# Rescheduling of the mixing-weight preparation, the spectral bind/unbind phase, the gate transposes and the expert weight splits across engines

A Trainium2 kernel in raw Bass, reviewed for correctness before it was run.

## The reference

~~~python
import numpy as np
import jax
import jax.numpy as jnp
def _softmax(x, axis=-1):
    return jax.nn.softmax(x, axis=axis)
def _gelu(x):
    return jax.nn.gelu(x, approximate=True)
def _silu(x):
    return jax.nn.silu(x)
def _sigmoid(x):
    return jax.nn.sigmoid(x)
def _layernorm(x, axis=-1, eps=1e-05):
    m = jnp.mean(x, axis=axis, keepdims=True)
    v = jnp.var(x, axis=axis, keepdims=True)
    return (x - m) / jnp.sqrt(v + eps)
def _scatter_add(tgt, idx, src, axis=0):
    return tgt.at[idx].add(src)
def _segment_sum(src, seg, n):
    return jax.ops.segment_sum(src, seg, n)
kernel_name = 'mk_perceiver_d1_seqx_r2_d69334'
def setup_inputs(seed: int=0):
    np.random.seed(seed)
    _w = jnp.asarray
    def _rec_inputs():
        import jax
        import jax.numpy as jnp
        _rk = jax.random.key(seed)
        x = -0.0002928 + 1 * jax.random.normal(jax.random.fold_in(_rk, 1), (32, 32, 512), jnp.float32)
        _lenS = 32 - jax.random.randint(jax.random.fold_in(_rk, 7), (32,), 0, max(1, 32 // 4) + 1, jnp.int32)
        _lenS2 = 257 - jax.random.randint(jax.random.fold_in(_rk, 8), (32,), 0, max(1, 257 // 4) + 1, jnp.int32)
        _ctx_1024P = jax.random.normal(jax.random.fold_in(_rk, 11), (32, 16, 512), jnp.float32)
        _ctx_1024c = jax.random.dirichlet(jax.random.fold_in(_rk, 511), 0.3 * jnp.ones((16,), jnp.float32), (32, 257))
        _ctx_1024t = jnp.einsum('bsk,bkd->bsd', _ctx_1024c, _ctx_1024P)
        _ctx_1024t = _ctx_1024t * jax.lax.rsqrt(jnp.mean(jnp.square(_ctx_1024t)) + 1e-12) * 0.953939
        ctx_1024 = -1.39393e-06 + 0.999914 * (_ctx_1024t + 0.3 * jax.random.normal(jax.random.fold_in(_rk, 611), (32, 257, 512), jnp.float32))
        _validS = jnp.arange(32)[None, :] < _lenS[:, None]
        _validS2 = jnp.arange(257)[None, :] < _lenS2[:, None]
        _causal = jnp.tril(jnp.ones((32, 32), dtype=bool))
        mask_1x1xSxS2_ik0 = jnp.where(jnp.broadcast_to(_validS2[0:1, None, None, :], (1, 1, 32, 257)), 0, 1).astype(jnp.int32)
        return (x, ctx_1024, mask_1x1xSxS2_ik0)
    x, ctx_1024, mask_1x1xSxS2_ik0 = _rec_inputs()
    def _L0_xattn_setup():
        import jax, jax.numpy as jnp
        import numpy as np
        B, S, D, H = (2, 1024, 512, 16)
        DK = D // H
        key = jax.random.key(seed)
        ks = jax.random.split(key, 12)
        std = 1.0 / np.sqrt(D)
        inp = {'query': jax.random.normal(ks[0], (B, S, D), jnp.float32), 'key': jax.random.normal(ks[1], (B, S, D), jnp.float32), 'value': jax.random.normal(ks[2], (B, S, D), jnp.float32), 'mask': jnp.tril(jnp.ones((S, S), jnp.int32))[None, None, :, :], 'Wq': jax.random.normal(ks[3], (D, D), jnp.float32) * std, 'bq': jax.random.normal(ks[4], (D,), jnp.float32) * std, 'Wk': jax.random.normal(ks[5], (D, D), jnp.float32) * std, 'bk': jax.random.normal(ks[6], (D,), jnp.float32) * std, 'Wv': jax.random.normal(ks[7], (D, D), jnp.float32) * std, 'bv': jax.random.normal(ks[8], (D,), jnp.float32) * std, 'Wo': jax.random.normal(ks[9], (D, D), jnp.float32) * std, 'bo': jax.random.normal(ks[10], (D,), jnp.float32) * std}
        return inp
    _L0_xattn_all = _L0_xattn_setup()
    _L0_xattn_in = {k: v for k, v in _L0_xattn_all.items() if k in ('Wq', 'bq', 'Wk', 'bk', 'Wv', 'bv', 'Wo', 'bo')}
    del _L0_xattn_all
    def _L0_attn_setup():
        import jax, jax.numpy as jnp
        import numpy as np
        D = 512
        def _bind(a, b):
            return jnp.fft.irfft(jnp.fft.rfft(a, axis=-1) * jnp.fft.rfft(b, axis=-1), n=a.shape[-1], axis=-1)
        def _unbind(s, q):
            return jnp.fft.irfft(jnp.fft.rfft(s, axis=-1) * jnp.conj(jnp.fft.rfft(q, axis=-1)), n=q.shape[-1], axis=-1)
        key = jax.random.key(seed)
        ks = jax.random.split(key, 7)
        scale = 1.0 / np.sqrt(D)
        x = jax.random.normal(ks[0], (4, 2048, D), dtype=jnp.float32)
        Wq = jax.random.normal(ks[1], (D, D), dtype=jnp.float32) * scale
        Wk = jax.random.normal(ks[2], (D, D), dtype=jnp.float32) * scale
        Wv = jax.random.normal(ks[3], (D, D), dtype=jnp.float32) * scale
        bq = jnp.zeros((D,), jnp.float32)
        bk = jnp.zeros((D,), jnp.float32)
        bv = jnp.zeros((D,), jnp.float32)
        return {'x': x, 'Wq': Wq, 'bq': bq, 'Wk': Wk, 'bk': bk, 'Wv': Wv, 'bv': bv}
    _L0_attn_all = _L0_attn_setup()
    _L0_attn_in = {k: v for k, v in _L0_attn_all.items() if k in ('Wq', 'bq', 'Wk', 'bk', 'Wv', 'bv')}
    del _L0_attn_all
    def _L0_ffn_setup():
        import jax, jax.numpy as jnp
        import numpy as np
        D = 512
        H = 2048
        E = 8
        B, N = (2, 1024)
        key = jax.random.key(seed)
        ks = jax.random.split(key, 5)
        x = jax.random.normal(ks[0], (B, N, D), dtype=jnp.float32)
        W1 = jax.random.normal(ks[1], (E, D, H), dtype=jnp.float32) / np.sqrt(D)
        W2 = jax.random.normal(ks[2], (E, H, D), dtype=jnp.float32) / np.sqrt(H)
        Wg = jax.random.normal(ks[3], (D, E), dtype=jnp.float32) / np.sqrt(D)
        bg = jax.random.normal(ks[4], (E,), dtype=jnp.float32) * 0.01
        return {'x': x, 'W1': W1, 'W2': W2, 'Wg': Wg, 'bg': bg}
    _L0_ffn_all = _L0_ffn_setup()
    _L0_ffn_in = {k: v for k, v in _L0_ffn_all.items() if k in ('W1', 'W2', 'Wg', 'bg')}
    del _L0_ffn_all
    return {'x': x, 'ctx_1024': ctx_1024, 'mask_1x1xSxS2_ik0': mask_1x1xSxS2_ik0, 'L0_xattn_Wq': _L0_xattn_in['Wq'], 'L0_xattn_bq': _L0_xattn_in['bq'], 'L0_xattn_Wk': _L0_xattn_in['Wk'], 'L0_xattn_bk': _L0_xattn_in['bk'], 'L0_xattn_Wv': _L0_xattn_in['Wv'], 'L0_xattn_bv': _L0_xattn_in['bv'], 'L0_xattn_Wo': _L0_xattn_in['Wo'], 'L0_xattn_bo': _L0_xattn_in['bo'], 'L0_attn_Wq': _L0_attn_in['Wq'], 'L0_attn_bq': _L0_attn_in['bq'], 'L0_attn_Wk': _L0_attn_in['Wk'], 'L0_attn_bk': _L0_attn_in['bk'], 'L0_attn_Wv': _L0_attn_in['Wv'], 'L0_attn_bv': _L0_attn_in['bv'], 'L0_ffn_W1': _L0_ffn_in['W1'], 'L0_ffn_W2': _L0_ffn_in['W2'], 'L0_ffn_Wg': _L0_ffn_in['Wg'], 'L0_ffn_bg': _L0_ffn_in['bg']}
def reference(x, ctx_1024, mask_1x1xSxS2_ik0, L0_xattn_Wq, L0_xattn_bq, L0_xattn_Wk, L0_xattn_bk, L0_xattn_Wv, L0_xattn_bv, L0_xattn_Wo, L0_xattn_bo, L0_attn_Wq, L0_attn_bq, L0_attn_Wk, L0_attn_bk, L0_attn_Wv, L0_attn_bv, L0_ffn_W1, L0_ffn_W2, L0_ffn_Wg, L0_ffn_bg):
    import jax
    import jax.numpy as jnp
    def _L0_xattn_ref(query, key, value, mask, Wq, bq, Wk, bk, Wv, bv, Wo, bo):
        import jax, jax.numpy as jnp
        import numpy as np
        B, S, D, H = (2, 1024, 512, 16)
        DK = D // H
        b = query.shape[0]
        Q = query @ Wq.T + bq
        K = key @ Wk.T + bk
        V = value @ Wv.T + bv
        Q = Q.reshape(b, -1, H, DK).transpose(0, 2, 1, 3)
        K = K.reshape(b, -1, H, DK).transpose(0, 2, 1, 3)
        V = V.reshape(b, -1, H, DK).transpose(0, 2, 1, 3)
        scores = jnp.einsum('bhqd,bhkd->bhqk', Q, K) / jnp.sqrt(jnp.float32(DK))
        scores = jnp.where(mask == 0, -jnp.inf, scores)
        weights = jax.nn.softmax(scores, axis=-1)
        attn = jnp.einsum('bhqk,bhkd->bhqd', weights, V)
        attn = attn.transpose(0, 2, 1, 3).reshape(b, -1, D)
        return attn @ Wo.T + bo
    def _L0_attn_ref(x, Wq, bq, Wk, bk, Wv, bv):
        import jax, jax.numpy as jnp
        import numpy as np
        D = 512
        def _bind(a, b):
            return jnp.fft.irfft(jnp.fft.rfft(a, axis=-1) * jnp.fft.rfft(b, axis=-1), n=a.shape[-1], axis=-1)
        def _unbind(s, q):
            return jnp.fft.irfft(jnp.fft.rfft(s, axis=-1) * jnp.conj(jnp.fft.rfft(q, axis=-1)), n=q.shape[-1], axis=-1)
        q = jnp.einsum('bsd,de->bse', x, Wq) + bq
        k = jnp.einsum('bsd,de->bse', x, Wk) + bk
        v = jnp.einsum('bsd,de->bse', x, Wv) + bv
        x_k = _bind(k, v)
        s = jnp.sum(x_k, axis=1, keepdims=True)
        out = _unbind(s, q)
        return out
    def _L0_ffn_ref(x, W1, W2, Wg, bg):
        import jax, jax.numpy as jnp
        import numpy as np
        D = 512
        H = 2048
        E = 8
        B, N = (2, 1024)
        b, n, d = x.shape
        e = Wg.shape[1]
        xf = x.reshape(b * n, d)
        logits = xf @ Wg + bg
        one_hot = jax.nn.one_hot(jnp.argmax(logits, axis=-1), e, dtype=x.dtype)
        h = jax.nn.gelu(jnp.einsum('td,edh->eth', xf, W1), approximate=True)
        y = jnp.einsum('eth,ehd->etd', h, W2)
        out = jnp.einsum('etd,te->td', y, one_hot)
        return out.reshape(b, n, d)
    x = x + _L0_xattn_ref(_layernorm(x, axis=-1), ctx_1024, ctx_1024, mask_1x1xSxS2_ik0, L0_xattn_Wq, L0_xattn_bq, L0_xattn_Wk, L0_xattn_bk, L0_xattn_Wv, L0_xattn_bv, L0_xattn_Wo, L0_xattn_bo)
    x = x + _L0_attn_ref(_layernorm(x, axis=-1), L0_attn_Wq, L0_attn_bq, L0_attn_Wk, L0_attn_bk, L0_attn_Wv, L0_attn_bv)
    x = x + _L0_ffn_ref(_layernorm(x, axis=-1), L0_ffn_W1, L0_ffn_W2, L0_ffn_Wg, L0_ffn_bg)
    return x
_drawn_inputs = setup_inputs
def setup_inputs(seed=0):
    import zlib
    import numpy as np
    out = dict(_drawn_inputs(seed))
    spreads = {'L0_attn_bq': (0.0, 0.1), 'L0_attn_bk': (0.0, 0.1), 'L0_attn_bv': (0.0, 0.1)}
    factors = {'L0_xattn_bk': 64.0,
     'L0_ffn_W1': 57.772,
     'L0_ffn_W2': 48.014,
     'L0_ffn_Wg': 51.044,
     'L0_ffn_bg': 64.0}
    for name, (base, spread) in spreads.items():
        noise = np.random.default_rng([zlib.crc32(name.encode()), seed]).standard_normal(out[name].shape)
        drawn = base * np.exp(spread * noise) if base else spread * noise
        out[name] = jnp.asarray(drawn.astype(out[name].dtype))
    for name, factor in factors.items():
        out[name] = (out[name] * factor).astype(out[name].dtype)
    return out
~~~

## The kernel before

This version passed the check below.

Parts that the change does not touch are left out, as marked.

~~~python
from contextlib import ExitStack
from itertools import count
import concourse.bass as bass
from concourse import mybir
F32 = mybir.dt.float32
F16 = mybir.dt.float16
I32 = mybir.dt.int32
U32 = mybir.dt.uint32
ALU = mybir.AluOpType
ACT = mybir.ActivationFunctionType
AX_X = mybir.AxisListType.X
P = 128
B, S, D = 32, 32, 512
L = 257
H = 16
DK = D // H
KC = D // P
HC = P // DK
T = B * S
NT = T // P
PB = 2
STEPS = B // PB
BIAS_TILES = {3: (0, 1), 6: (2, 3), 9: (4, 5), 10: (6, 7)}
SUM_STEPS = {1: 0, 4: 1, 7: 2}
HALF_SUM_STEPS = {2: 0, 5: 1, 8: 2}
LAST_ROWS = 4 * PB * (D // P)
LM = 256
PAIRS = PB * KC
P_BLOCKS = 2 * KC * LM // P + 1
E, FF = 8, 2048
FC = FF // P
CAP = 160
CB = CAP - P
ROUNDS = -(-T // CAP)
PIECES = 8
NF = D // 2
HT = NT // 2
EPS = 1e-5
SX = 2.0 ** 8
SW = 2.0 ** 12
SK = 2.0 ** 6
SP_ = 2.0 ** 12
SF = 2.0 ** 8
SG = 2.0 ** 6
S2 = 2.0 ** 7
SH = 2.0 ** 3
NEG = -1e30
ISD = 1.0 / (float(DK) ** 0.5)
def perceiver_block(nc, i, out):
    ctx = ExitStack()
    with ctx:
        def sem(name):
            return ctx.enter_context(nc.semaphore(name))
        KB = 1024
        arena = ctx.enter_context(nc.sbuf_tensor("arena", [P, 204 * KB // 4], F32))
        banks = [ctx.enter_context(nc.psum_tensor(f"bank{n}", [P, 512], F32)) for n in range(8)]
        BA, BB, BC, BD, BE, BF, BG, BH = banks
        PROJ_BANKS = (BA, BB, BE)
        SCORE_BANKS = (BC, BD, BF, BH)
        HALF = P // 2
        TR_BANKS = (BE, BF, BG, BH)
        FOLD_BANKS = (BC, BA, BD, BB)
        H_BANKS = (BA, BB, BE, BF)
        FIRST_BANKS = (BG, BH, BA, BB)
# ... lines 65 to 176 left out
        W_HALF = 4 * KB
# ... lines 178 to 202 left out
        PW = KC * 512
        PIECE = 8 * KB
# ... lines 205 to 238 left out
        wo_ps x1_done fold_ps fold_hi fold_free wt_sums wt_halves wt_rows ab_split abias_ps abias_done wt_hi wt_lo spec_ps spec_done
        products unbound irfft_ps x2_done chain_dve chain_pool pool_waits
        gate_landed l2_shift l2_normal x2_stored l2_stored x_rows_landed own_done xt_ps ids_ps wg_split l2_hi l2_lo lt_ps lt_done logits_ps onehot_done rank_ps count_ps routed
        e_landed0 e_landed1 e_landed2 e_landed3 e_landed4 e_landed5 e_landed6 e_landed7 e_hi e_lo perm_done first_ps xs_done h_ps gelu_done h_hi h_lo
# ... lines 243 to 358 left out
        def _(pool):
# ... lines 360 to 414 left out
            def attention_rows(m):
# ... lines 416 to 420 left out
                last.then_inc(s["att_copied"], 1)
            def step(st, nxt=True):
                last_values(st)
                if not is_first(st):
                    attention_rows(st - 1)
                last_keys(st, 0)
                if nxt:
                    queries_of(st + 1)
                last_keys(st, 1)
            queries_of(0)
            step(0)
            step(1)
            with pool.Fori(1, STEPS // 2 - 1) as k:
                for par in range(2):
                    step(k * 2 + par)
            step(STEPS - 2)
            step(STEPS - 1, nxt=False)
            attention_rows(STEPS - 1)
            def l2_lo(t):
                pool.wait_ge(s["l2_hi"], t + 1)
                g.tensor_tensor(l2_tile(1, t), l2_f[:, t, :], l2_tile(0, t), ALU.subtract).then_inc(s["l2_lo"], 1)
            for n in range(2, 5):
                power(n)
            for t in LN_GROUPS[4]:
                l2_lo(t)
            power(5)
            l2_lo(LN_GROUPS[5][0])
            l2_lo(LN_GROUPS[5][1])
            power(6)
            out_rows = out.rearrange("b q d -> (b q) d")
            def scatter(n, e):
                for part in range(2):
                    pool.wait_ge(s["y_out" if part else "y_head"], n + 1)
                    pool.sem_inc(s["pool_waits"], 1)
                    g.indirect_dma_start(out=out_rows, out_offset=bass.IndirectOffsetOnAxis(
                                             ap=ids[part][:, e, 1:2].bitcast(U32), axis=0),
                                         in_=y_rows[part], in_offset=None, bounds_check=T - 1, oob_is_err=False
                                         ).then_inc(s["scattered"], 16)
            def gather_tokens(e):
                for part in range(2):
                    g.indirect_dma_start(out=x_rows[part], out_offset=None, in_=i["l2_dram"],
                                         in_offset=bass.IndirectOffsetOnAxis(ap=ids[part][:, e, 0:1].bitcast(U32), axis=0)
                                         ).then_inc(s["x_rows_landed"], 16)
            def expert(n, e):
# ... lines 465 to 472 left out
                for part in range(2):
                    g.indirect_dma_start(out=x2_rows[part], out_offset=None, in_=i["x2_dram"],
                                         in_offset=bass.IndirectOffsetOnAxis(ap=ids[part][:, e, 0:1].bitcast(U32), axis=0)
                                         ).then_inc(s["rows_landed"], 16)
# ... lines 477 to 495 left out
        def _(act):
# ... lines 497 to 526 left out
                if n == 5:
                    weight_hi(wo, wo_stage, "wo_landed")
                if n == 6:
                    act.wait_ge(s["ctx_landed0"], 16)
                    hi(ctx_hl[0][0], ctx_stage[0], SX).then_inc(s["split_hi"], 1)
            act.wait_ge(s["last_ps"], 1)
            hi(klast[0], BE[:, 0:KC * B].rearrange("p (c b) -> p c b", c=KC), SK / (SX * SW)).then_inc(s["last_hi"], 1)
            act.wait_ge(s["last_ps"], 2)
            hi(vlast[0], BF[0:B, :], 1.0 / SW).then_inc(s["last_hi"], 1)
            def mixing_weights_hi(k, n):
                if n == 0:
                    act.wait_ge(s["wt_halves"], 2 * k + 2)
                    a.activation(wt_sum[0:1, 1], wt_b[k][0:1, 0], ACT.Copy)
                    a.activation(wt_sum[0:1, 0], wt_b[k][0:1, 1], ACT.Copy).then_inc(s["wt_rows"], 1)
                    act.wait_ge(s["wt_rows"], k + 1)
                else:
                    act.wait_ge(s["wt_lo"], 2 * k + 1)
                hi(wt[k][n][0], (wt_a[k], wt_sum)[n], SW).then_inc(s["wt_hi"], 1)
            def fold_hi(n):
                act.wait_ge(s["fold_ps"], n + 1)
                hi(wf[n // KC][0][:, n % KC, :], FOLD_BANKS[n % 4][:], SF / (SW * SW)).then_inc(s["fold_hi"], 1)
            def step(st, par, landed, cur=True, prev=True, nxt=True, mixing=None):
                n0 = st * 8
                def k_hi(c):
                    if cur:
                        act.wait_ge(s["proj_ps"], n0 + c + 1)
                        hi(kT[0][:, c, :, 0:LM], proj_bank(c)[:].rearrange("p (b x) -> p b x", b=PB),
                           SK / (SX * SW)).then_inc(s["proj_hi"], 1)
                    else:
                        fold_hi(2 * c)
                        fold_hi(2 * c + 1)
# ... lines 558 to 573 left out
                def attention_hi():
                    act.wait_ge(s["pv_ps"], st * 2)
                    hi(att_st[0], pv_rows, 1.0 / SP_).then_inc(s["pv_hi"], 1)
                if prev:
                    p_hi(st - 1, 1)
                k_hi(0)
                k_hi(1)
                if nxt:
                    act.wait_ge(s[f"ctx_landed{1 - par}"], landed)
                    hi(ctx_hl[1 - par][0], ctx_stage[1 - par], SX).then_inc(s["split_hi"], 1)
                k_hi(2)
                k_hi(3)
                if mixing is not None:
                    mixing_weights_hi(*mixing)
                if prev and cur:
                    act.wait_ge(s["att_copied"], from_zero(st - 1))
                    attention_hi()
                v_hi(0)
                if cur:
                    exp(st, 0)
                v_hi(1)
                if cur:
                    p_hi(st, 0)
                v_hi(2)
                if cur:
                    exp(st, 1)
                v_hi(3)
                if not cur:
                    act.wait_ge(s["att_copied"], st - 1)
                    attention_hi()
            step(0, 0, 16, prev=False)
            for st in range(1, STEPS - 1):
                step(st, st % 2, (st + 1) // 2 * 16 + 16, mixing=mixing_of(st))
            step(STEPS - 1, 1, 0, nxt=False)
            step(STEPS, 0, 0, cur=False, nxt=False)
            act.wait_ge(s["abias_ps"], 1)
            hi(dft_bias, BG[:, 0:KC * 4].rearrange("p (c m) -> p c m", c=KC), 1.0 / (SW * SW)).then_inc(s["abias_done"], 1)
            def piece_hi(n, k):
                at = piece_stage(n, k)
                act.wait_ge(s[f"e_landed{at}"], piece_landed(n, k))
# ... lines 614 to 622 left out
            def gate_transpose_out(t):
                act.wait_ge(s["lt_ps"], t + 1)
                a.activation(l2T[:, t].rearrange("p h c x -> p (h c x)"), (BG, BH)[t % 2][:].bitcast(F16), ACT.Copy
                             ).then_inc(s["lt_done"], 1)
            for n, (m, c, half) in enumerate(SPEC_ORDER):
                if n == 6:
                    tokens_hi(ln1T_tile, NT, 1)
                act.wait_ge(s["spec_ps"], n + 1)
                a.activation(spec[m][half][:, c, :], (BC, BD)[n % 2][:], ACT.Identity,
                             bias=dft_bias[:, c, m:m + 1], scale=1.0 / (SX * SF)).then_inc(s["spec_done"], 1)
                if n in EARLY_PIECES:
                    piece_hi(0, EARLY_PIECES.index(n))
# ... lines 635 to 637 left out
                if n == 20:
                    for t in range(HT):
                        l2_split(t)
            act.wait_ge(s["unbound"], 2)
            for t in range(HT):
                gate_transpose_out(t)
            act.wait_ge(s["l2_shift"], 1)
            for t in LN_GROUPS[5]:
                a.activation(l2_f[:, t, :], x_tok[:, t, :], ACT.Identity, bias=shift[:, t:t + 1],
                             scale=rstd[:, t:t + 1]).then_inc(s["l2_normal"], 1)
                l2_split(t)
            act.wait_ge(s["unbound"], 4)
            gate_transpose_out(HT)
            l2_split(HT + 2)
# ... lines 652 to 655 left out
            for k in range(4, PIECES - 1):
                piece_hi(0, k)
            def expert(n, prev=True, nxt=True):
                for k in range(FC // 2):
                    act.wait_ge(s["h_ps"], n * 8 + k + 1)
# ... lines 661 to 691 left out
        def _(dve):
# ... lines 693 to 726 left out
            dve.wait_ge(s["consts_landed"], 16 * (6 + HC))
            v.tensor_scalar(bq_scaled, bq_col, SX, None, ALU.mult).then_inc(s["bq_done"], 1)
            tokens_lo(lnT_tile, 0, range(HT))
            token_stats(1)
            v.tensor_scalar(mask_bias, mask_int, 0.0, NEG, ALU.is_equal, ALU.mult)
            k_bias = [kT[n][:, :, :, L] for n in range(2)]
            bk_all = bk_col.unsqueeze(2).broadcast_to((P, KC, PB))
            v.tensor_scalar(k_bias[0], bk_all, SK, None, ALU.mult).then_inc(s["chain_dve"], 1)
            dve.wait_ge(s["chain_dve"], next(chain))
            lo(k_bias[1], bk_all, SK, k_bias[0])
# ... lines 737 to 747 left out
            bv_all = bv_col.unsqueeze(2).broadcast_to((P, KC, P))
            v.tensor_scalar(bv_bc[0], bv_all, SW, None, ALU.mult).then_inc(s["chain_dve"], 1)
            dve.wait_ge(s["chain_dve"], next(chain))
            lo(bv_bc[1], bv_all, SW, bv_bc[0])
# ... lines 752 to 779 left out
            def weight_sums(k):
                dve.wait_ge(s[f"wt_landed{k}"], 16)
                v.tensor_tensor(wt_sum, wt_a[k], wt_b[k], ALU.add).then_inc(s["wt_sums"], 1)
                dve.wait_ge(s["wt_sums"], 2 * k + 1)
                v.tensor_tensor(wt_b[k], wt_a[k], wt_b[k], ALU.subtract).then_inc(s["wt_sums"], 1)
            def weight_half_sums(k):
                dve.wait_ge(s["wt_sums"], 2 * k + 2)
# ... lines 787 to 791 left out
            def mixing_weights_lo(k, n):
                dve.wait_ge(s["wt_hi"], 2 * k + n + 1)
                lo(wt[k][n][1], (wt_a[k], wt_sum)[n], SW, wt[k][n][0]).then_inc(s["wt_lo"], 1)
            def fold_lo(n):
                dve.wait_ge(s["fold_hi"], n + 1)
                lo(wf[n // KC][1][:, n % KC, :], FOLD_BANKS[n % 4][:], SF / (SW * SW), wf[n // KC][0][:, n % KC, :]
                   ).then_inc(s["fold_free"], 1)
            def step(st, par, cur=True, prev=True, nxt=True, mixing=None):
                n0 = st * 8
                def k_lo(c):
# ... lines 802 to 805 left out
                    else:
                        fold_lo(2 * c)
                        fold_lo(2 * c + 1)
                def v_lo(t):
                    if cur:
                        dve.wait_ge(s["proj_hi"], n0 + 5 + t)
# ... lines 812 to 827 left out
                def reciprocals(m, b):
                    js = slice(b * KC, b * KC + KC)
                    dve.wait_ge(s["exp_done"], m * 8 + 4 + 4 * b)
                    v.tensor_scalar(sums_scaled[:, js], score_sums[:, js], 1.0 / SP_, None, ALU.mult
                                    ).then_inc(s["sums_sc"], 1)
                    dve.wait_ge(s["sums_sc"], m * 2 + 1 + b)
# ... lines 834 to 840 left out
                def attention_lo():
                    dve.wait_ge(s["pv_hi"], st)
                    lo(att_st[1], pv_rows, 1.0 / SP_, att_st[0]).then_inc(s["pv_free"], 2)
                if not cur:
                    p_lo(st - 1, 1)
                k_lo(0)
                if prev and cur:
                    p_lo(st - 1, 1)
                k_lo(1)
                k_lo(2)
                if not prev:
                    k_lo(3)
                if nxt:
                    dve.wait_ge(s["split_hi"], st + 2)
                    lo(ctx_hl[1 - par][1], ctx_stage[1 - par], SX, ctx_hl[1 - par][0]).then_inc(s["split_lo"], 1)
                if prev:
                    k_lo(3)
                if mixing is not None:
                    mixing_weights_lo(*mixing)
                if prev and cur:
                    attention_lo()
                if not prev:
                    v_lo(0)
                if cur:
                    if prev:
                        dve.wait_ge(s["last_f32"], st * 2)
                    else:
                        dve.wait_ge(s["vlast_stored"], 32)
                    for j in range(KC):
                        scores(j)
                    maxima(0)
                if prev:
                    v_lo(0)
                if cur:
                    reciprocals(st, 0)
                v_lo(1)
                if cur:
                    for j in range(KC, PAIRS):
                        scores(j)
                    maxima(1)
                v_lo(2)
                if cur:
                    p_lo(st, 0)
                    reciprocals(st, 1)
                v_lo(3)
                if not cur:
                    attention_lo()
            step(0, 0, prev=False)
            for st in range(1, STEPS - 1):
                step(st, st % 2, mixing=mixing_of(st))
                if st in SUM_STEPS:
                    weight_sums(SUM_STEPS[st])
                if st in HALF_SUM_STEPS:
                    weight_half_sums(HALF_SUM_STEPS[st])
                for n in BIAS_TILES.get(st, ()):
                    add_bias(n)
            step(STEPS - 1, 1, nxt=False)
            step(STEPS, 0, cur=False, nxt=False)
            def x1(t):
                dve.wait_ge(s["wo_ps"], t + 1)
# ... lines 901 to 917 left out
            dve.wait_ge(s["chain_dve"], next(chain))
            variances(LN_GROUPS[3])
            normalise(3, xhat1)
            def piece_lo(n, k):
                dve.wait_ge(s["e_hi"], n * 8 + k + 1)
                lo(w_hl[k][1], e_stage[piece_stage(n, k)], SG if k < 4 else S2, w_hl[k][0]).then_inc(s["e_lo"], 1)
            rr, ii, ri, ir = (bind_sums[:, n] for n in range(4))
            a1, a2, b2 = (lhs_bind[:, n] for n in range(3))
            def bind(half, parity):
                bs = slice(half * (B // 2), (half + 1) * (B // 2))
                k_, v_ = (spec[m][half][:, 2 * parity:2 * parity + 2] for m in (1, 2))
                by_batch = prod.rearrange("p r (b q) -> p r b q", q=S)
                done = (half * 2 + parity) * 6
                dve.wait_ge(s["spec_done"], half * 12 + parity * 6 + 4)
                v.tensor_tensor(prod, k_, v_, ALU.mult).then_inc(s["products"], 1)
                dve.wait_ge(s["products"], done + 1)
                v.reduce_sum(bind_sums[:, 0:2, parity, bs], by_batch, AX_X).then_inc(s["products"], 1)
                dve.wait_ge(s["products"], done + 2)
                v.tensor_tensor(prod[:, 0], k_[:, 0], v_[:, 1], ALU.mult)
                v.tensor_tensor(prod[:, 1], k_[:, 1], v_[:, 0], ALU.mult).then_inc(s["products"], 1)
                dve.wait_ge(s["products"], done + 3)
                v.reduce_sum(bind_sums[:, 2:4, parity, bs], by_batch, AX_X).then_inc(s["products"], 1)
                dve.wait_ge(s["products"], done + 4)
                at = (slice(None), parity, bs)
                v.tensor_tensor(a1[at], rr[at], ii[at], ALU.subtract)
                v.tensor_tensor(a2[at], ri[at], ir[at], ALU.add)
                last = v.tensor_tensor(b2[at], ii[at], rr[at], ALU.subtract)
                if parity == 0:
                    last.then_inc(s["chain_dve"], 1)
                    dve.wait_ge(s["chain_dve"], next(chain))
                    at = (slice(0, 1), 0, bs)
                    v.tensor_copy(a1[at], rr[at])
                    v.tensor_copy(b2[at], ii[at])
                    last = v.memset(a2[at], 0.0)
                last.then_inc(s["chain_dve"], 1)
                dve.wait_ge(s["chain_dve"], next(chain))
            def unbind(half, parity):
                bs = slice(half * (B // 2), (half + 1) * (B // 2))
                def over_tokens(z):
                    return z[:, parity, bs].unsqueeze(2).broadcast_to((P, B // 2, S))
                def part(m, r):
                    return spec[m][half][:, 2 * parity + r].rearrange("p (b q) -> p b q", q=S)
                n = half * 2 + parity
                dve.wait_ge(s["spec_done"], half * 12 + parity * 6 + 6)
                for r, (c0, c1) in enumerate(((a1, a2), (a2, b2))):
                    v.tensor_tensor(part(1, r), part(0, 0), over_tokens(c0), ALU.mult)
                    v.tensor_tensor(prod[:, r].rearrange("p (b q) -> p b q", q=S), part(0, 1), over_tokens(c1), ALU.mult
                                    ).then_inc(s["products"], 1)
                for r in range(2):
                    dve.wait_ge(s["products"], 6 * n + 5 + r)
                    last = v.tensor_tensor(part(1, r), part(1, r), prod[:, r].rearrange("p (b q) -> p b q", q=S), ALU.add)
                last.then_inc(s["unbound"], 1)
                dve.wait_ge(s["unbound"], n + 1)
            def x2(t):
                bank = (BA, BB, BE, BF)[t % 4]
                even, odd = bank[:, 0:NF], bank[:, NF:D]
                both = x_tok[:, t, :].rearrange("p (h n) -> p h n", h=2)
                dve.wait_ge(s["irfft_ps"], t + 1)
                v.tensor_tensor(both, both, even.unsqueeze(1).broadcast_to((P, 2, NF)), ALU.add
                                ).then_inc(s["chain_dve"], 1)
                dve.wait_ge(s["chain_dve"], next(chain))
                v.tensor_tensor(both[:, 0], both[:, 0], odd, ALU.add)
# ... lines 980 to 982 left out
            def l2_lo(t):
                dve.wait_ge(s["l2_hi"], t + 1)
                v.tensor_tensor(l2_tile(1, t), l2_f[:, t, :], l2_tile(0, t), ALU.subtract).then_inc(s["l2_lo"], 1)
            piece_lo(0, 0)
            bind(0, 0)
            tokens_lo(ln1T_tile, NT, range(HT, NT))
            unbind(0, 0)
            piece_lo(0, 1)
            bind(0, 1)
            unbind(0, 1)
            piece_lo(0, 2)
            bind(1, 0)
            unbind(1, 0)
            for t in range(HT):
                last = x2(t)
            last.then_inc(s["chain_dve"], 1)
            dve.wait_ge(s["chain_dve"], next(chain))
            variances(LN_GROUPS[4], SX ** -2)
            dve.wait_ge(s["wg_split"], 1)
            lo(wg_hl[1], wg_stage, SG, wg_hl[0]).then_inc(s["wg_split"], 1)
            normalise(4, l2_f)
            bind(1, 1)
            unbind(1, 1)
            for n, (t, u) in ((5, LN_GROUPS[5]), (6, LN_GROUPS[6])):
                x2(t)
                x2(u).then_inc(s["chain_dve"], 1)
                dve.wait_ge(s["chain_dve"], next(chain))
                variances((t, u), SX ** -2)
                if n == 5:
                    dve.wait_ge(s["ln_rstd"], n + 1)
                    v.scalar_tensor_tensor(shift[:, t:u + 1], mean_var[:, t:u + 1, 0], -1.0, rstd[:, t:u + 1],
                                           ALU.mult, ALU.mult).then_inc(s["l2_shift"], 1)
            normalise(6, l2_f)
            dve.wait_ge(s["l2_lo"], HT + 2)
            for t in LN_GROUPS[6]:
                l2_lo(t)
            piece_lo(0, 3)
            def by_tile(z):
                return z.unsqueeze(1).broadcast_to((P, NT, E))
# ... lines 1022 to 1072 left out
                v.tensor_tensor(y_rows[0], BE[:], x2_rows[0], ALU.add).then_inc(s["y_head"], 1)
                v.tensor_tensor(y_rows[1], BF[0:CB, :], x2_rows[1], ALU.add).then_inc(s["y_out"], 1)
            def expert(n, prev=True, nxt=True, first=False):
                for k in range(FC // 2):
                    dve.wait_ge(s["h_hi"], n * 8 + k + 1)
                    v.scalar_tensor_tensor(hid_hl[1][:, 2 * k:2 * k + 2, :], hid_f[k % 4], SH,
                                           hid_hl[0][:, 2 * k:2 * k + 2, :], ALU.mult, ALU.subtract
                                           ).then_inc(s["h_lo"], 1)
                    if first and k == 2:
                        take_ids(0)
                    if k == 1:
                        piece_lo(n, PIECES - 1)
                    elif nxt and k % 2:
                        piece_lo(n + 1, k // 2 - 1)
                if nxt:
                    piece_lo(n + 1, 3)
                if prev:
                    rows_out(n - 1)
                if nxt:
                    gathered(n + 1)
                    for k in range(4, PIECES - 1):
                        piece_lo(n + 1, k)
            def round_(r, first):
                if first:
                    slots(slot_of[:, :, 0])
                    dve.wait_ge(s["count_ps"], 1)
                    v.reduce_max(most, BE[:, 0:E], AX_X).then_inc(s["chain_dve"], 1)
                    dve.wait_ge(s["chain_dve"], next(chain))
                    v.tensor_scalar(more_rounds, most, float(CAP), None, ALU.is_gt).then_inc(s["routed"], 1)
                    piece_lo(0, 4)
                    first_gathered(0)
                    first_gathered(1)
                    piece_lo(0, 5)
                    first_gathered(2)
                    first_gathered(3)
                    slots(own_rank)
                    piece_lo(0, 6)
                else:
                    slots(own_rank)
                    take_ids(r)
                    for k in range(PIECES - 1):
                        piece_lo(r * E, k)
                    gathered(r * E)
                expert(r * E, prev=False, first=first)
                with dve.Fori(1, E - 1) as e:
                    expert(r * E + e)
                expert(r * E + (E - 1), nxt=False)
                rows_out(r * E + (E - 1))
            round_(0, True)
            dve.wait_ge(s["routed"], 1)
            with dve.If(dve.value_load(more_rounds[0:1, 0:1], min_val=0, max_val=1) > 0):
                with dve.Fori(1, ROUNDS) as r:
                    v.tensor_scalar(own_rank, own_rank, -float(CAP), None, ALU.add).then_inc(s["ranks_moved"], 1)
                    dve.wait_ge(s["scattered"], r * (32 * E))
                    dve.wait_ge(s["ranks_moved"], r)
                    round_(r, False)
        @block.tensor
        def _(pe):
# ... lines 1131 to 1145 left out
            def queries(ns):
                for n in ns:
                    half, c = divmod(n, KC)
                    pe.wait_ge(s["q_f32"], from_zero(n - 1))
                    split_product((BC, BD)[n % 2][:], wq, lnT,
                                  lambda k: (slice(None), k, slice(c * P, (c + 1) * P)),
                                  lambda k: (slice(None), k, slice(half * D, (half + 1) * D))).then_inc(s["q_ps"], 1)
            pe.wait_ge(s["ident_landed"], 16)
            transpose_tokens(0, xhat0, 0)
# ... lines 1155 to 1179 left out
            split_product(BF[0:B, :], ctxl, wv, lambda k: (slice(None), k, slice(None)),
                          lambda k: (slice(None), k, slice(None))).then_inc(s["last_ps"], 1)
            pe.wait_ge(s["w_lo"], 4)
            split_product(BG[:], bv_bc, wo, lambda k: (slice(None), k, slice(None)),
                          lambda k: (slice(None), k, slice(None))).then_inc(s["bias_ps"], 1)
            def fold(n):
                mm, c = divmod(n, KC)
# ... lines 1187 to 1200 left out
            def context_chunk(st, z, k):
                if isinstance(st, int):
                    return ctx_hl[st % 2][z][:, k, :]
                return ctx_all[:, bass.ds(st % 2 * 2 + z, 1), k, :].rearrange("p a x -> p (a x)")
            def step(st, cur=True, prev=True):
                n0 = st * 8
                if cur:
# ... lines 1208 to 1290 left out
            for t in range(NT):
# ... lines 1292 to 1296 left out
                split_product((BE, BF, BA, BB)[t % 4][:], attT, wo,
                              lambda k: (slice(None), k, slice(t * P, (t + 1) * P)),
                              lambda k: (slice(None), k, slice(None))).then_inc(s["wo_ps"], 1)
                if t == NT - 2:
                    pe.wait_ge(s["abias_done"], 1)
# ... lines 1302 to 1304 left out
            pe.wait_ge(s["tr_free"], NT + HT)
            def spectra(ns):
                for n in ns:
                    mm, c, half = SPEC_ORDER[n]
                    pe.wait_ge(s["spec_done"], from_zero(n - 1))
                    split_product((BC, BD)[n % 2][:], wf[mm], ln1T[half],
                                  lambda k: (slice(None), k, slice(c * P, (c + 1) * P)),
                                  lambda k: (slice(None), k, slice(None))).then_inc(s["spec_ps"], 1)
            def back(t, parity):
                pe.wait_ge(s["x2_done"], from_zero(t - 3))
                pe.wait_ge(s["unbound"], 2 * (t // HT) + parity + 1)
                return product((BA, BB, BE, BF)[t % 4][:, parity * NF:(parity + 1) * NF],
                               [(spec[1][t // HT][:, c, t % HT * P:(t % HT + 1) * P], idft[:, c, :])
                                for c in (2 * parity, 2 * parity + 1)])
            def gate_transpose(t):
                pe.wait_ge(s["l2_lo"], t + 1)
                pe.wait_ge(s["lt_done"], from_zero(t - 1))
# ... lines 1322 to 1324 left out
                        slot = n * KC + c
                        last = m.transpose(bank[:, slot * P:(slot + 1) * P], l2_tile(n, t)[:, c * P:(c + 1) * P], ident16)
                last.then_inc(s["lt_ps"], 1)
            def gate(t):
                pe.wait_ge(s["lt_done"], t + 1)
                return product(BC[:, t * E:(t + 1) * E],
                               [(l2T[:, t, u, c, :], wg_hl[z][:, c, :]) for c in range(KC)
                                for u, z in ((0, 0), (0, 1), (1, 0))])
            spectra(range(6))
            transpose_tokens(NT, xhat1, 1)
            spectra(range(6, 12))
            pe.wait_ge(s["tr_free"], 2 * NT)
            spectra(range(12, 18))
            pe.wait_ge(s["idft_landed"], 16)
            for t in range(HT):
                for parity in range(2):
                    last = back(t, parity)
                last.then_inc(s["irfft_ps"], 1)
            spectra(range(18, 24))
            for t in range(HT):
                gate_transpose(t)
            for t in range(HT, NT):
                back(t, 0)
            for t in range(HT, NT):
                back(t, 1).then_inc(s["irfft_ps"], 1)
            pe.wait_ge(s["wg_split"], 2)
            pe.wait_ge(s["spec_done"], 24)
            for t in range(HT):
                gate(t)
            gate_transpose(HT)
            gate_transpose(HT + 1)
            gate_transpose(HT + 2)
            gate(HT)
            gate_transpose(HT + 3)
            for t in range(HT + 1, NT):
                last = gate(t)
            last.then_inc(s["logits_ps"], 1)
            pe.wait_ge(s["onehot_done"], 1)
# ... lines 1363 to 1392 left out
            def rows(n):
# ... lines 1394 to 1398 left out
                last.then_inc(s["yt_ps"], 1)
            def expert(n, prev=True, nxt=True, first=False):
                pe.wait_ge(s["xs_done"], n * 2 + 2)
                for k in range(FC // 2):
# ... lines 1403 to 1412 left out
                    last.then_inc(s["h_ps"], 1)
                    if first and k == 1:
                        slot_ids(0)
                for c in range(KC):
# ... lines 1417 to 1419 left out
                    for f in range(FC):
                        if c == 0 and f % 2 == 0:
                            pe.wait_ge(s["h_lo"], n * 8 + f // 2 + 1)
                        for u, z in ((0, 0), (0, 1), (1, 0)):
                            last = m.matmul((BC, BD)[c % 2][:, 0:CAP], w[u][:, f, :], hid_hl[z][:, f, :],
                                            start=(f == 0 and u + z == 0), stop=(f == FC - 1 and u == 1))
                    last.then_inc(s["y_ps"], 1)
                    if c == 0 and prev:
                        pe.wait_ge(s["gelu_done"], n * 8 + 8)
                        rows(n - 1)
                    if nxt and c == (1 if first else 0):
                        token_transposes(n + 1)
            def round_(r, first=False):
                if first:
                    first_gather()
                else:
                    slot_ids(r)
                    token_transposes(r * E)
                expert(r * E, prev=False, first=first)
                with pe.Fori(1, E - 1) as e:
                    expert(r * E + e)
                expert(r * E + (E - 1), nxt=False)
                rows(r * E + (E - 1))
            round_(0, True)
            with pe.If(pe.value_load(more_rounds[0:1, 0:1], min_val=0, max_val=1) > 0):
                with pe.Fori(1, ROUNDS) as r:
                    round_(r)
SPEC_ORDER = [(m, 2 * a + r, h) for h in range(2) for a in range(2) for m in (1, 2, 0) for r in range(2)]
EARLY_PIECES = (1, 7, 13, 19)
LN_GROUPS = [range(HT), range(HT, NT)] * 2 + [range(HT), range(HT, HT + 2), range(HT + 2, NT)]
def host_constants():
    import numpy as np
    n = np.arange(D)
    f = np.concatenate([np.arange(0, NF, 2), np.arange(1, NF, 2)])
    ang = 2 * np.pi * ((n[:, None] * f[None, :]) % D) / D
    h = NF // 2
    fwd = np.concatenate([np.cos(ang)[:, :h], -np.sin(ang)[:, :h], np.cos(ang)[:, h:], -np.sin(ang)[:, h:]], 1)
    fwd[:, h] = np.where(n % 2, -1.0, 1.0)
    inv = fwd.T * (2.0 / D)
    inv[0] /= 2
# ... lines 1460 to 1463 left out
    def chunks(a):
        return np.ascontiguousarray(a.reshape(KC, P, -1).swapaxes(0, 1))
    e, g = np.arange(P)[:, None], np.arange(h)[None, :]
    even, odd = 2 * np.pi * ((2 * e * np.arange(h + 1)) % D) / D, 2 * np.pi * ((e * (2 * g + 1)) % D) / D
    half = np.stack([np.concatenate([np.cos(even), -np.sin(even[:, 1:h])], 1),
# ... lines 1469 to 1475 left out
    return {
# ... lines 1477 to 1482 left out
        "own_head": np.tile(np.repeat(np.eye(2, dtype=np.float32), DK, 0), (2, 1)),
        "slot_iota": np.tile(np.arange(1, CAP + 1, dtype=np.float32), (P, 1)),
        "tri16": np.triu(np.ones((P, P), np.float16), 1),
        "ones16": np.ones((P, P), np.float16),
        "rank_order": np.tile(np.arange(E, 0, -1, dtype=np.float32), (P, 1)),
        "tok_ids": np.stack([np.arange(T), np.arange(T) - 2 * T], 1).reshape(NT, P, 2).swapaxes(0, 1).astype(np.float16),
        "id_offset": np.tile(np.array([0, 2 * T], np.float32), (P, 1)),
        "diag": np.tile(np.eye(PAIRS, dtype=np.float32), (LAST_ROWS // PAIRS, 1)),
# ... lines 1491 to 1521 left out
def kernel(**inputs):
# ... lines 1523 to 1527 left out
    i = {n: nc.dram_tensor(f"in_{n}", a.shape, mybir.dt.from_np(a.dtype), kind="ExternalInput").ap()
         for n, a in arrays.items()}
    i["vlast_dram"] = nc.dram_tensor("vlast_dram", (2, B, D), F16, kind="Internal").ap()
    i["l2_dram"] = nc.dram_tensor("l2_dram", (T, 2 * D), F16, kind="Internal").ap()
    i["x2_dram"] = nc.dram_tensor("x2_dram", (T, D), F32, kind="Internal").ap()
    out = nc.dram_tensor("out", (B, S, D), F32, kind="ExternalOutput").ap()
# ... lines 1534 to 1537 left out
~~~

## The change

The change shortens stalls on the critical engines without altering the arithmetic. The key and value spectra of the second token half are computed before its query spectra, so both binds can run before either unbind. The first four gate transposes move behind the inverse transforms, and the Pool low-part subtractions move behind the last unbind. The two one-row mixing-weight copies on the scalar engine move to the end of their step, with their completion wait moved to the next mixing step. The first step's value split and the expert piece splits are reordered on the vector engine.

~~~diff
--- before.py
+++ after.py
@@ -440,8 +440,9 @@
                 pool.wait_ge(s["l2_hi"], t + 1)
                 g.tensor_tensor(l2_tile(1, t), l2_f[:, t, :], l2_tile(0, t), ALU.subtract).then_inc(s["l2_lo"], 1)
             for n in range(2, 5):
                 power(n)
+            pool.wait_ge(s["unbound"], 4)
             for t in LN_GROUPS[4]:
                 l2_lo(t)
             power(5)
             l2_lo(LN_GROUPS[5][0])
@@ -535,14 +536,15 @@
             hi(vlast[0], BF[0:B, :], 1.0 / SW).then_inc(s["last_hi"], 1)
             def mixing_weights_hi(k, n):
                 if n == 0:
                     act.wait_ge(s["wt_halves"], 2 * k + 2)
-                    a.activation(wt_sum[0:1, 1], wt_b[k][0:1, 0], ACT.Copy)
-                    a.activation(wt_sum[0:1, 0], wt_b[k][0:1, 1], ACT.Copy).then_inc(s["wt_rows"], 1)
-                    act.wait_ge(s["wt_rows"], k + 1)
                 else:
                     act.wait_ge(s["wt_lo"], 2 * k + 1)
+                    act.wait_ge(s["wt_rows"], k + 1)
                 hi(wt[k][n][0], (wt_a[k], wt_sum)[n], SW).then_inc(s["wt_hi"], 1)
+            def mixing_weights_rows(k):
+                a.activation(wt_sum[0:1, 1], wt_b[k][0:1, 0], ACT.Copy)
+                a.activation(wt_sum[0:1, 0], wt_b[k][0:1, 1], ACT.Copy).then_inc(s["wt_rows"], 1)
             def fold_hi(n):
                 act.wait_ge(s["fold_ps"], n + 1)
                 hi(wf[n // KC][0][:, n % KC, :], FOLD_BANKS[n % 4][:], SF / (SW * SW)).then_inc(s["fold_hi"], 1)
             def step(st, par, landed, cur=True, prev=True, nxt=True, mixing=None):
@@ -597,8 +599,10 @@
                 v_hi(2)
                 if cur:
                     exp(st, 1)
                 v_hi(3)
+                if mixing is not None and mixing[1] == 0:
+                    mixing_weights_rows(mixing[0])
                 if not cur:
                     act.wait_ge(s["att_copied"], st - 1)
                     attention_hi()
             step(0, 0, 16, prev=False)
@@ -858,20 +862,17 @@
                 if mixing is not None:
                     mixing_weights_lo(*mixing)
                 if prev and cur:
                     attention_lo()
-                if not prev:
-                    v_lo(0)
                 if cur:
                     if prev:
                         dve.wait_ge(s["last_f32"], st * 2)
                     else:
                         dve.wait_ge(s["vlast_stored"], 32)
                     for j in range(KC):
                         scores(j)
                     maxima(0)
-                if prev:
-                    v_lo(0)
+                v_lo(0)
                 if cur:
                     reciprocals(st, 0)
                 v_lo(1)
                 if cur:
@@ -926,10 +927,10 @@
             def bind(half, parity):
                 bs = slice(half * (B // 2), (half + 1) * (B // 2))
                 k_, v_ = (spec[m][half][:, 2 * parity:2 * parity + 2] for m in (1, 2))
                 by_batch = prod.rearrange("p r (b q) -> p r b q", q=S)
-                done = (half * 2 + parity) * 6
-                dve.wait_ge(s["spec_done"], half * 12 + parity * 6 + 4)
+                done = BIND_PRODUCTS[half][parity]
+                dve.wait_ge(s["spec_done"], BIND_SPECTRA[half][parity])
                 v.tensor_tensor(prod, k_, v_, ALU.mult).then_inc(s["products"], 1)
                 dve.wait_ge(s["products"], done + 1)
                 v.reduce_sum(bind_sums[:, 0:2, parity, bs], by_batch, AX_X).then_inc(s["products"], 1)
                 dve.wait_ge(s["products"], done + 2)
@@ -957,15 +958,15 @@
                     return z[:, parity, bs].unsqueeze(2).broadcast_to((P, B // 2, S))
                 def part(m, r):
                     return spec[m][half][:, 2 * parity + r].rearrange("p (b q) -> p b q", q=S)
                 n = half * 2 + parity
-                dve.wait_ge(s["spec_done"], half * 12 + parity * 6 + 6)
+                dve.wait_ge(s["spec_done"], UNBIND_SPECTRA[half][parity])
                 for r, (c0, c1) in enumerate(((a1, a2), (a2, b2))):
                     v.tensor_tensor(part(1, r), part(0, 0), over_tokens(c0), ALU.mult)
                     v.tensor_tensor(prod[:, r].rearrange("p (b q) -> p b q", q=S), part(0, 1), over_tokens(c1), ALU.mult
                                     ).then_inc(s["products"], 1)
                 for r in range(2):
-                    dve.wait_ge(s["products"], 6 * n + 5 + r)
+                    dve.wait_ge(s["products"], UNBIND_PRODUCTS[half][parity] + 1 + r)
                     last = v.tensor_tensor(part(1, r), part(1, r), prod[:, r].rearrange("p (b q) -> p b q", q=S), ALU.add)
                 last.then_inc(s["unbound"], 1)
                 dve.wait_ge(s["unbound"], n + 1)
             def x2(t):
@@ -991,9 +992,8 @@
             bind(0, 1)
             unbind(0, 1)
             piece_lo(0, 2)
             bind(1, 0)
-            unbind(1, 0)
             for t in range(HT):
                 last = x2(t)
             last.then_inc(s["chain_dve"], 1)
             dve.wait_ge(s["chain_dve"], next(chain))
@@ -1001,8 +1001,9 @@
             dve.wait_ge(s["wg_split"], 1)
             lo(wg_hl[1], wg_stage, SG, wg_hl[0]).then_inc(s["wg_split"], 1)
             normalise(4, l2_f)
             bind(1, 1)
+            unbind(1, 0)
             unbind(1, 1)
             for n, (t, u) in ((5, LN_GROUPS[5]), (6, LN_GROUPS[6])):
                 x2(t)
                 x2(u).then_inc(s["chain_dve"], 1)
@@ -1081,12 +1082,13 @@
                     if first and k == 2:
                         take_ids(0)
                     if k == 1:
                         piece_lo(n, PIECES - 1)
-                    elif nxt and k % 2:
-                        piece_lo(n + 1, k // 2 - 1)
+                    elif nxt and k == 3:
+                        piece_lo(n + 1, 0)
                 if nxt:
-                    piece_lo(n + 1, 3)
+                    for k in range(1, 4):
+                        piece_lo(n + 1, k)
                 if prev:
                     rows_out(n - 1)
                 if nxt:
                     gathered(n + 1)
@@ -1333,21 +1335,21 @@
             spectra(range(6))
             transpose_tokens(NT, xhat1, 1)
             spectra(range(6, 12))
             pe.wait_ge(s["tr_free"], 2 * NT)
-            spectra(range(12, 18))
+            spectra(range(12, 16))
             pe.wait_ge(s["idft_landed"], 16)
             for t in range(HT):
                 for parity in range(2):
                     last = back(t, parity)
                 last.then_inc(s["irfft_ps"], 1)
-            spectra(range(18, 24))
-            for t in range(HT):
-                gate_transpose(t)
+            spectra(range(16, 24))
             for t in range(HT, NT):
                 back(t, 0)
             for t in range(HT, NT):
                 back(t, 1).then_inc(s["irfft_ps"], 1)
+            for t in range(HT):
+                gate_transpose(t)
             pe.wait_ge(s["wg_split"], 2)
             pe.wait_ge(s["spec_done"], 24)
             for t in range(HT):
                 gate(t)
@@ -1443,9 +1445,14 @@
             round_(0, True)
             with pe.If(pe.value_load(more_rounds[0:1, 0:1], min_val=0, max_val=1) > 0):
                 with pe.Fori(1, ROUNDS) as r:
                     round_(r)
-SPEC_ORDER = [(m, 2 * a + r, h) for h in range(2) for a in range(2) for m in (1, 2, 0) for r in range(2)]
+SPEC_ORDER = ([(m, 2 * a + r, 0) for a in range(2) for m in (1, 2, 0) for r in range(2)]
+              + [(m, 2 * a + r, 1) for ms in ((1, 2), (0,)) for a in range(2) for m in ms for r in range(2)])
+BIND_SPECTRA = ((4, 10), (16, 20))
+UNBIND_SPECTRA = ((6, 12), (22, 24))
+BIND_PRODUCTS = ((0, 6), (12, 16))
+UNBIND_PRODUCTS = ((4, 10), (20, 22))
 EARLY_PIECES = (1, 7, 13, 19)
 LN_GROUPS = [range(HT), range(HT, NT)] * 2 + [range(HT), range(HT, HT + 2), range(HT + 2, NT)]
 def host_constants():
     import numpy as np
~~~

## The check

The check is the build for the chip, then a run in the instruction-level simulator with its race detector on. The run must end, and the outputs must be finite and agree with the reference within bounds. The ways it can end:

A. it passes
B. a data race: two accesses to the same memory (SBUF, PSUM or DRAM) that nothing orders, a PSUM bank conflict among them
C. a semaphore race: a wait that different increments can meet, or an increment or clear that is not ordered with a wait and can change what the wait sees
D. deadlock or hang: instructions wait on each other for ever, whether the build finds the cycle, the simulator stops, or the run times out
E. NaN or inf turns up in an output or on the way
F. wrong values: finite, but they differ from the reference by more than the check allows
G. a read of memory that was never written or still holds another tile's data, or an access out of bounds
H. the build refuses the kernel: no space, an operand or instruction that the hardware rules do not allow, or a check of the builder such as low-precision accumulation
I. the chip stops the program with an error

## The review, before the run

**Spectra order.** Half 1 now has indices 12–15 = (m 1,2; c 0,1), 16–19 = (m 1,2; c 2,3), 20–21 = (0; c 0,1) and 22–23 = (0; c 2,3). `BIND_SPECTRA` (16, 20) and `UNBIND_SPECTRA` (22, 24) match. Safe.

**`products`.** Each bind adds 4 and each unbind adds 2. The order b00 u00 b01 u01 b10 b11 u10 u11 starts at 0, 4, 6, 10, 12, 16, 20, 22, as the tables say. `chain` is drawn in emission order. `unbound` still rises 1, 2, 3, 4 in n order.

**`prod`, `bind_sums`, `lhs_bind`.** `prod` is rewritten by `bind(1, 1)` only after `products` reaches 16, when the last reduce has finished. The sums are indexed by parity and batch, so deferring `unbind(1, 0)` loses nothing.

**PE, ACT, DVE, Pool cycle.**
- `back(t<4)` needs `unbound` 1 and 2 only.
- ACT's `l2_split` at n == 20 needs `normalise(4, l2_f)`, which still precedes `bind(1, 1)`.
- Pool's new `unbound` 4 wait stands after `power(4)`, so it cannot block that normalise.
- `back(4..7)` needs `x2_done` 1–4 and `unbound` 3 and 4.
- The gate transposes then need Pool's `l2_lo`, and ACT is waiting at `gate_transpose_out(0)`.
- `power(5)` follows the Pool subtractions. No cycle.

**PSUM.** `back` uses BA/BB/BE/BF, the transposes BG/BH, and gate uses BC after `spec_done` 24. Safe.

**Expert pieces.** The order of `e_lo` increments is unchanged; pieces 1 and 2 are only later. Their next PE use is the following expert. The stage ring likely closes no cycle here.

**`v_lo(0)` in step 0.** It now follows `maxima(0)`, as in every other step. It could hang only if PE's first step needs that bank freed before scores 0–3, which would be an ordering unlike the steady one. Low risk.

**Mixing weights: least trust.** The old n == 0 branch copied two rows out of `wt_b[k]`, waited on `wt_rows`, and only then ran `hi(wt[k][0][0], wt_a[k], SW)`. The new one runs `hi` first and calls `mixing_weights_rows(k)` after `v_hi(3)`.

The read-after-write on `wt_sum` is covered by the moved `act.wait_ge(s["wt_rows"], k + 1)`. The open question is whether `wt_b[k]` still exists by then. The arena map is not shown, but the waits speak about it:
- The n == 1 branch waits for `wt_lo` 2k+1, the end of `lo(wt[k][0][1], wt_a[k], ...)`. `hi(wt[k][1][0], wt_sum)` reads nothing from that instruction. The wait is needed only if `wt[k][1]` lies over `wt_a[k]`.
- `wt_a[k]` and `wt_b[k]` appear to be [P, 2, 512] fp32, 4 KiB each. A hi/lo fp16 pair `wt[k][n]` is also 4 KiB. The natural in-place partner for `wt[k][0]` is `wt_b[k]`.
- The old `wt_rows` wait stood directly before a `hi` that does not read `wt_sum`. This kernel does place waits for same-engine write-after-read, for example between the add and the subtract in `weight_sums`.
- `wt_landed0..2` suggests three resident slots, and `wt_sum` is shared, so space is tight.

If so, the row copy reads fp16 pairs as fp32. A hi value is about 0.09 · 4096 ≈ 360, bits near 0x5DA0. As the upper half of an fp32 word that is about 2^60. At n == 1, `hi(wt[k][1][0], wt_sum, SW)` multiplies by 2^12 and overflows fp16 to inf. `lo` and the fold then make NaN, which reaches the output through `spec`.

The detector would probably stay silent: ACT's `exp(st, 1)` follows DVE's `maxima(1)`, which follows DVE's `lo`, so the accesses are ordered. No shown line closes this suspicion. A separate home for `wt[k][0]` would make the change correct.

**Other overlays.** `l2_f` and `l2_tile(0, t<4)` are now written before `unbind(1, 0)`. Explicit `unbound` waits guard `l2T`, which suggests that the l2 tiles do not lie over half 1's spectra.

Chances: A 37%, B 5%, C 1%, D 4%, E 41%, F 9%, G 1%, H 1%, I 1%.

Forecast: E.

## The result

The version produced NaN or inf.

~~~text
NonfiniteError: arena has 509 nonfinite elements, 0.388336181640625%
~~~

## The repair

A later version passed the same check. Against the failing version:

~~~diff
--- before.py
+++ after.py
@@ -529,25 +529,24 @@
                     weight_hi(wo, wo_stage, "wo_landed")
                 if n == 6:
                     act.wait_ge(s["ctx_landed0"], 16)
                     hi(ctx_hl[0][0], ctx_stage[0], SX).then_inc(s["split_hi"], 1)
             act.wait_ge(s["last_ps"], 1)
             hi(klast[0], BE[:, 0:KC * B].rearrange("p (c b) -> p c b", c=KC), SK / (SX * SW)).then_inc(s["last_hi"], 1)
             act.wait_ge(s["last_ps"], 2)
             hi(vlast[0], BF[0:B, :], 1.0 / SW).then_inc(s["last_hi"], 1)
             def mixing_weights_hi(k, n):
-                if n == 0:
-                    act.wait_ge(s["wt_halves"], 2 * k + 2)
-                else:
+                act.wait_ge(s["wt_rows"], k + 1)
+                if n == 1:
                     act.wait_ge(s["wt_lo"], 2 * k + 1)
-                    act.wait_ge(s["wt_rows"], k + 1)
                 hi(wt[k][n][0], (wt_a[k], wt_sum)[n], SW).then_inc(s["wt_hi"], 1)
             def mixing_weights_rows(k):
+                act.wait_ge(s["wt_halves"], 2 * k + 2)
                 a.activation(wt_sum[0:1, 1], wt_b[k][0:1, 0], ACT.Copy)
                 a.activation(wt_sum[0:1, 0], wt_b[k][0:1, 1], ACT.Copy).then_inc(s["wt_rows"], 1)
             def fold_hi(n):
                 act.wait_ge(s["fold_ps"], n + 1)
                 hi(wf[n // KC][0][:, n % KC, :], FOLD_BANKS[n % 4][:], SF / (SW * SW)).then_inc(s["fold_hi"], 1)
             def step(st, par, landed, cur=True, prev=True, nxt=True, mixing=None):
                 n0 = st * 8
                 def k_hi(c):
                     if cur:
@@ -573,18 +572,20 @@
                     act.wait_ge(s["recip_done"], m * 2 + 1 + b)
                     for j in range(b * KC, b * KC + KC):
                         hi(p_hl[0][b][:, j - b * KC, :], sm[:, j, 0:LM], recip[:, j:j + 1]).then_inc(s["p_hi"], 1)
                 def attention_hi():
                     act.wait_ge(s["pv_ps"], st * 2)
                     hi(att_st[0], pv_rows, 1.0 / SP_).then_inc(s["pv_hi"], 1)
                 if prev:
                     p_hi(st - 1, 1)
                 k_hi(0)
+                if mixing is not None and mixing[1] == 0:
+                    mixing_weights_rows(mixing[0])
                 k_hi(1)
                 if nxt:
                     act.wait_ge(s[f"ctx_landed{1 - par}"], landed)
                     hi(ctx_hl[1 - par][0], ctx_stage[1 - par], SX).then_inc(s["split_hi"], 1)
                 k_hi(2)
                 k_hi(3)
                 if mixing is not None:
                     mixing_weights_hi(*mixing)
                 if prev and cur:
@@ -594,20 +595,18 @@
                 if cur:
                     exp(st, 0)
                 v_hi(1)
                 if cur:
                     p_hi(st, 0)
                 v_hi(2)
                 if cur:
                     exp(st, 1)
                 v_hi(3)
-                if mixing is not None and mixing[1] == 0:
-                    mixing_weights_rows(mixing[0])
                 if not cur:
                     act.wait_ge(s["att_copied"], st - 1)
                     attention_hi()
             step(0, 0, 16, prev=False)
             for st in range(1, STEPS - 1):
                 step(st, st % 2, (st + 1) // 2 * 16 + 16, mixing=mixing_of(st))
             step(STEPS - 1, 1, 0, nxt=False)
             step(STEPS, 0, 0, cur=False, nxt=False)
             act.wait_ge(s["abias_ps"], 1)
~~~

## Which parts matter

Each of these was run through the same check:

- only the part of the repair at lines 538 to 545 (from `if n == 0:`) of the failing version: deadlocked ("DeadlockException: Deadlock detected! / simulate(): machine quiescent with 7 timeline(s) still parked — deadlock: /   core 0 I-130: parked on SemWait { wait: SyncWait { sync_type: semaphore, id: 161, ant_name: Some("p_lo"), wait_mode: sem_ge_imm, wait_value: Some(28), wait_reg: None }, receive_overhead_ns: 0 }")
- only the part of the repair at lines 582 to 582 (from `k_hi(1)`) of the failing version: failed with a data race ("RaceCondition: Single-core race (core 0) / WRITE(arena) without proper synchronization with prior op READ(arena) which is DVE instruction #161, but this WRITE is only synchronized with DVE instructions through #158. / Prior Instruction I-3058 : DVE TensorTensor out=[dt.float32@arena_set+46592:[[52224, 128], [1, 512]]] in=[dt.float32@arena_set+45056:[[52224, 128], [1, 512]], dt.float32@arena_set+45568:[[52224, 128], [1, 512]]] op=AluOpType.subtract  update:S[wt_halves]++1")
- only the part of the repair at lines 603 to 604 (from `if mixing is not None and mixing[1] == 0:`) of the failing version: deadlocked ("DeadlockException: Deadlock detected! / simulate(): machine quiescent with 7 timeline(s) still parked — deadlock: /   core 0 I-140: parked on SemWait { wait: SyncWait { sync_type: semaphore, id: 161, ant_name: Some("p_lo"), wait_mode: sem_ge_imm, wait_value: Some(36), wait_reg: None }, receive_overhead_ns: 0 }")
- the repair without its part at lines 538 to 545 (from `if n == 0:`) of the failing version: failed with a data race ("RaceCondition: Single-core race (core 0) / WRITE(arena) without proper synchronization with prior op READ(arena) which is DVE instruction #161, but this WRITE is only synchronized with DVE instructions through #158. / Prior Instruction I-3052 : DVE TensorTensor out=[dt.float32@arena_set+46592:[[52224, 128], [1, 512]]] in=[dt.float32@arena_set+45056:[[52224, 128], [1, 512]], dt.float32@arena_set+45568:[[52224, 128], [1, 512]]] op=AluOpType.subtract  update:S[wt_halves]++1")
- the repair without its part at lines 582 to 582 (from `k_hi(1)`) of the failing version: deadlocked ("DeadlockException: Deadlock detected! / simulate(): machine quiescent with 7 timeline(s) still parked — deadlock: /   core 0 I-130: parked on SemWait { wait: SyncWait { sync_type: semaphore, id: 161, ant_name: Some("p_lo"), wait_mode: sem_ge_imm, wait_value: Some(28), wait_reg: None }, receive_overhead_ns: 0 }")
- the repair without its part at lines 603 to 604 (from `if mixing is not None and mixing[1] == 0:`) of the failing version: produced NaN or inf, as before

## Why

**The fault.** Before the change, `mixing_weights_hi(k, 0)` ran in this order: wait for `wt_halves`, copy two rows of `wt_b[k]` into `wt_sum`, wait for `wt_rows`, then `hi(wt[k][0][0], wt_a[k], SW)`. The change calls `mixing_weights_rows(mixing[0])` after `v_hi(3)`, at the end of the step. By then that `hi` has run, and a wait in between (`p_hi(st, 0)` waits on `recip_done`, and DVE's `reciprocals(st, 0)` stands after its `mixing_weights_lo`) puts DVE's `lo` for n == 0 earlier too. The copy then reads `wt_b[k]` after its bytes have been replaced, apparently by the fp16 parts of `wt[k][0]`.

**The arithmetic fits.**
- 509 is 0.388336181640625% of 131072, which is 128 × 2 × 512. That is the size of a whole `wt` output, not of a row copy.
- The copied rows are finite fp32. The `hi` of the next mixing step scales `wt_sum` by `SW` = 2^12 into fp16 and overflows from about |v| = 16.
- Two adjacent fp16 read as one fp32 pass 16 when the upper one is at least 2.75 (0x4180).
- A sum of four weights of spread 0.044, times 4096, has spread about 362. About 0.6% of such values lie below 2.75, or 3 of 512, so about 509 of 512 overflow.
- Low parts are far below 2.75, so the other row stays finite.

The accesses are ordered, so no race was reported; the order was wrong.

**The repair.** It calls the copy after `k_hi(0)`, before the `hi` of n == 0, and puts the `wt_halves` wait inside `mixing_weights_rows`. Both n now wait for `wt_rows`. That restores the old order, copy before overwrite, with the copy placed earlier in the step. It cures the fault.

**What the runs decide.**
- Without the part at 603–604, the early copy is right but the late copy still follows it, and NaN or inf returns. The late call is the fault.
- The part at 538–545 alone deadlocks. The waiter, `mixing_weights_hi(k, 0)` on `wt_rows`, stands earlier in ACT's code; the holder, the copy after `v_hi(3)`, stands later in the same step. ACT waits for itself.
- The repair without 582 deadlocks because no copy is left to raise `wt_rows`. With 603–604 alone the n == 0 step passes and n == 1 starves. The printed `p_lo` waits, 28 and 36, are downstream: DVE's `mixing_weights_lo` stands before `p_lo(st, 0)`. Their gap of 8 fits one step.
- The part at 582 alone, and the repair without 538–545, race. The early copy writes `wt_sum` without waiting for the half sums, and the printed subtract, one of them, still reads it. That names one access which the moved `wt_halves` wait protects.

So all three parts are needed together. The spectra order, bind and unbind tables, Pool wait, gate transposes, `v_lo(0)` order and expert pieces are untouched by the repair and pass with it.

**Not settled.** The arena map and the bodies of `hi` and `weight_half_sums` are left out, so the overlay of `wt[k][0]` on `wt_b[k]` and the sum of four weights are inferred. The failing instruction, its k and the kind of nonfinite value are not printed. Whether the `wt_rows` wait at n == 0 is needed, given that ACT runs its own code in order, was not run.

## On a chip

It would do harm on a chip: the copy is issued after the overwriting `hi` on the same engine, and the Trainium skill's page "PSUM — Partial Sum Buffer" says ScalarE's queue is strict FIFO, and by the waits DVE's `lo`, which itself waits on `wt_hi`, lies between the two, so the copy would read the replaced bytes and corrupt the mixing weights. This rests on the code order and on the inferred overlay; nothing shown says whether the chip's fp16 overflow gives inf or some other wrong value.

## The review in hindsight

The review was right in letter and, as far as the evidence shows, in cause. The step that decided it was asking why the old code waited where it did: "The old `wt_rows` wait stood directly before a `hi` that does not read `wt_sum`." A wait that its reader does not need may protect something else, here apparently the rows of `wt_b[k]`.

It also sized the buffers (a 4 KiB fp16 pair against a 4 KiB fp32 tile), carried a typical value of 360 through to an fp16 overflow, and explained why the race detector would be silent. The size of the failing array and the count of 509 agree with that arithmetic.

It stopped one step short of a sharper forecast: the fraction of fp16 values below 2.75 would have predicted that nearly all of one 512-element row overflows. With the arena map left out, a 37% chance of passing is no real flaw.

## What to carry to other kernels

When a read is moved later, list every write that now falls between its old place and its new one, including writes to other names that may share the bytes. A wait that stands before an instruction which does not read the awaited result often guards reuse of storage, so find what it protects before moving it. A race detector accepts a wrong order as long as it is an order. When a call moves, check that its own input wait still stands before it, and that a wait for its result on the same engine comes after it; the partial runs with the early copy but no input wait before it raced, and those where the result wait stood before the copy, or no copy was left, deadlocked.
